# Gated cross-attention with residual, then normalised sign-weight feed-forward with clipping

A Trainium2 kernel in raw Bass, and a series of changes to it. Each change is traced through the code, then its result is given.

The kernel splits 16 batches into G = 8 groups of GB = 2 and runs a software pipeline over the groups, with the last group L = 7 finished separately, batch by batch. The tensor engine transposes inputs, projects keys and values, forms scores, applies the attention weights and runs the feed-forward matmuls, all into eight PSUM banks that are reused for several purposes. The scalar engine empties banks and computes the exponentials. The vector engine computes statistics, masked minima, residuals and scaled outputs, and gpsimd handles reciprocal roots, mask terms, biases and part of the clipping. SBUF scratch tiles alternate between two slots by `g % 2`, and explicit semaphores, many of them counted per group or per batch, order the hand-overs between engines and DMA queues.

## The inputs

The reference program's inputs, by name, type and shape:

~~~text
x: float32 [16, 128, 256]
ctx_1024: float32 [16, 128, 256]
mask_BxS2_bk0: bool [16, 128]
g_xattn: float32 [1]
g_ffn: float32 [1]
L0_xattn_Wq: float32 [256, 256]
L0_xattn_bq: float32 [256]
L0_xattn_Wk: float32 [256, 256]
L0_xattn_bk: float32 [256]
L0_xattn_Wo: float32 [256, 256]
L0_xattn_bo: float32 [256]
L0_ffn_weights: float32 [256, 256]
L0_ffn_scale: float32 [256]
L0_ffn_bias: float32 [256]
~~~

## The kernel

This version passes the check below.

~~~python
from contextlib import ExitStack
import concourse.bass as bass
from concourse import mybir
ALU = mybir.AluOpType
ACT = mybir.ActivationFunctionType
AX = mybir.AxisListType
F32 = mybir.dt.float32
F32R = mybir.dt.float32r
U8 = mybir.dt.uint8
P = 128
WARM_UP = 18
EPS = 1e-5
CLIP = 100.0
MASKED = 3.0e38
CEILING = 1.5e38
def gated_xattn_ffn(nc, x, ctx, mask, g_xattn, g_ffn, wq, bq, wk, bk, wo, bo, w_ffn, scale_ffn, bias_ffn, out):
    B, S, D = x.shape
    assert S == P and ctx.shape[1] == P
    DC = D // P
    GB = 2
    G = B // GB
    T = GB * P
    L = G - 1
    x_rows = x.rearrange("b s d -> s b d")
    ctx_rows = ctx.rearrange("b s d -> s b d")
    out_rows = out.rearrange("b s d -> s b d")
    with ExitStack() as stack:
        def sb(name, shape, dt=F32):
            return stack.enter_context(nc.sbuf_tensor(name, shape, dt))
        def sem(name):
            return stack.enter_context(nc.semaphore(name))
        def bank(name):
            return stack.enter_context(nc.psum_tensor(name, [P, 512], F32))
        xT_bank, cT_bank, k_bank, z_bank = bank("ps_xT"), bank("ps_cT"), bank("ps_K"), bank("ps_Z")
        s_banks, o_bank, f_bank = [bank("ps_S0"), bank("ps_S1")], bank("ps_O"), bank("ps_F")
        by_chunk = lambda b: b[:, :].rearrange("p (c t) -> p c t", c=DC)
        by_row = lambda b: b[:, :].rearrange("p (b d) -> p b d", b=GB)
        ps_xT, ps_cT, ps_K = by_chunk(xT_bank), by_chunk(cT_bank), by_chunk(k_bank)
        ps_Z, ps_O, ps_F = by_row(z_bank), by_row(o_bank), by_row(f_bank)
        ps_wT = by_chunk(f_bank)
        last_O, last_F = [ps_O[:, 0], k_bank[:, 0:D]], [ps_F[:, 0], z_bank[:, 0:D]]
        last_x1T = [ps_xT[:, :, 0:P], ps_cT[:, :, P:2 * P]]
        ps_S = [s[:, 0:P] for s in s_banks]
        ps_PT = [s[:, P:2 * P] for s in s_banks]
        x_sb, ctx_sb = sb("x_sb", [P, B, D]), sb("ctx_sb", [P, B, D])
        xb_sb, x1_sb, out_sb = sb("xb_sb", [P, B, D]), sb("x1_sb", [P, B, D]), sb("out_sb", [P, B, D])
        xn = sb("xn", [P, B, D])
        mask_u8, mask_add = sb("mask_u8", [P, B, P], U8), sb("mask_add", [P, B, P])
        bn_x, bn_1 = sb("bn_x", [P, B, 6]), sb("bn_1", [P, B, 6])
        mv_x, mv_1 = sb("mv_x", [P, B, 2]), sb("mv_1", [P, B, 2])
        ve_x, ve_1 = sb("ve_x", [P, B]), sb("ve_1", [P, B])
        mr_x, nmr_x = sb("mr_x", [P, B]), sb("nmr_x", [P, B])
        rstd_x, rstd_1 = sb("rstd_x", [P, B]), sb("rstd_1", [P, B])
        smin, psum_p, recip_p = sb("smin", [P, B]), sb("psum_p", [P, B]), sb("recip_p", [P, B])
        xT = sb("xT", [P, 2, DC, T])
        cT_hi, cT_lo = sb("cT_hi", [P, 2, DC, T], F32R), sb("cT_lo", [P, 2, DC, T], F32R)
        K_sb = sb("K_sb", [P, 2, DC, T])
        Z_sb = sb("Z_sb", [P, 2, GB, D])
        t_sb, p_sb, PT_sb = sb("t_sb", [P, 2, GB, P]), sb("p_sb", [P, 2, GB, P]), sb("PT_sb", [P, 2, GB, P])
        x1T_hi, x1T_lo = sb("x1T_hi", [P, 2, DC, T], F32R), sb("x1T_lo", [P, 2, DC, T], F32R)
        y_scaled, y_biased, y_clip = (sb(n, [P, 2, GB, D]) for n in ("y_scaled", "y_biased", "y_clip"))
        wq_sb, wk_sb, wo_sb = sb("wq_sb", [P, DC, D]), sb("wk_sb", [P, DC, D]), sb("wo_sb", [P, DC, D])
        wq_neg = sb("wq_neg", [P, DC, D])
        w_sb, w_sign2, w_mid = sb("w_sb", [P, DC, D]), sb("w_sign2", [P, DC, D]), sb("w_mid", [P, DC, D])
        wqk_hi, wqk_lo = sb("wqk_hi", [P, DC, D], F32R), sb("wqk_lo", [P, DC, D], F32R)
        woT_hi, woT_lo = sb("woT_hi", [P, DC, D], F32R), sb("woT_lo", [P, DC, D], F32R)
        wT = sb("wT", [P, DC, D], F32R)
        wq_sum, wq_off, w_sum, w_mean = (sb(n, [P, DC]) for n in ("wq_sum", "wq_off", "w_sum", "w_mean"))
        vec_rows = sb("vec_rows", [2 * DC, P])
        bq_mean, bk_col, u_col = sb("bq_mean", [P, DC]), sb("bk_col", [P, DC]), sb("u_col", [P, DC])
        bo_sb, bo_g = sb("bo_sb", [P, D]), sb("bo_g", [P, D])
        scale_sb, scale_g = sb("scale_sb", [P, D]), sb("scale_g", [P, D])
        bias_sb, bias_g = sb("bias_sb", [P, 1, D]), sb("bias_g", [P, 1, D])
        gates, tanh_g = sb("gates", [P, 2]), sb("tanh_g", [P, 2])
        lim_pos, lim = sb("lim_pos", [P, 1]), sb("lim", [P, 2])
        ident, minus_half = sb("ident", [P, P]), sb("minus_half", [P, GB])
        ps_vec, ps_u = o_bank[:, 0:2 * DC], o_bank[:, 16:16 + DC]
        x_loaded, ctx_loaded = [sem(f"x_loaded{g}") for g in range(G)], [sem(f"ctx_loaded{g}") for g in range(G)]
        wq_loaded, wk_loaded, vecs_loaded, wo_loaded, w_loaded = (
            sem(n) for n in ("wq_loaded", "wk_loaded", "vecs_loaded", "wo_loaded", "w_loaded"))
        gates_loaded, bo_loaded, scale_loaded, bias_loaded, mask_loaded, stored = (
            sem(n) for n in ("gates_loaded", "bo_loaded", "scale_loaded", "bias_loaded", "mask_loaded", "stored"))
        zeroed, ident_ready, half_ready, mask_ready, tanh_ready = (
            sem(n) for n in ("zeroed", "ident_ready", "half_ready", "mask_ready", "tanh_ready"))
        bo_g_ready, affine_ready, lim_pos_ready, lim_ready = (
            sem(n) for n in ("bo_g_ready", "affine_ready", "lim_pos_ready", "lim_ready"))
        wq_sum_ready, ps_vec_ready, bq_ready, bk_ready, wq_off_ready, wq_neg_ready = (
            sem(n) for n in ("wq_sum_ready", "ps_vec_ready", "bq_ready", "bk_ready", "wq_off_ready", "wq_neg_ready"))
        ps_wqk_ready, wqk_hi_ready, wqk_lo_ready, ps_u_ready, u_ready = (
            sem(n) for n in ("ps_wqk_ready", "wqk_hi_ready", "wqk_lo_ready", "ps_u_ready", "u_ready"))
        ps_woT_ready, woT_hi_ready, woT_lo_ready = (sem(n) for n in ("ps_woT_ready", "woT_hi_ready", "woT_lo_ready"))
        sign2_ready, w_sum_ready, w_mean_ready, w_mid_ready, ps_wT_ready, wT_ready = (
            sem(n) for n in ("sign2_ready", "w_sum_ready", "w_mean_ready", "w_mid_ready", "ps_wT_ready", "wT_ready"))
        xT_prod, cT_prod, K_prod, Z_prod, S_prod, PT_prod, O_prod, x1T_prod, F_prod = (
            sem(n) for n in ("xT_prod", "cT_prod", "K_prod", "Z_prod", "S_prod", "PT_prod", "O_prod", "x1T_prod", "F_prod"))
        bn_x_done, mv_x_done, ve_x_done, rstd_x_done, mr_x_done, nmr_x_done, xn_done, xb_done = (
            sem(n) for n in ("bn_x_done", "mv_x_done", "ve_x_done", "rstd_x_done", "mr_x_done", "nmr_x_done", "xn_done",
                             "xb_done"))
        bn_1_done, mv_1_done, ve_1_done, rstd_1_done = (
            sem(n) for n in ("bn_1_done", "mv_1_done", "ve_1_done", "rstd_1_done"))
        xT_done, cT_hi_done, cT_lo_done, K_done, Z_done = (
            sem(n) for n in ("xT_done", "cT_hi_done", "cT_lo_done", "K_done", "Z_done"))
        t_done, p_done, PT_done, recip_done, x1_done = (
            sem(n) for n in ("t_done", "p_done", "PT_done", "recip_done", "x1_done"))
        x1T_hi_done, x1T_lo_done, scaled_done, biased_done, clip_done, out_done, pool_clip_done, pool_out_done = (
            sem(n) for n in ("x1T_hi_done", "x1T_lo_done", "scaled_done", "biased_done", "clip_done", "out_done",
                             "pool_clip_done", "pool_out_done"))
        rows = lambda g: slice(g * GB, (g + 1) * GB)
        block = stack.enter_context(nc.Block())
        @block.sync
        def _(sp):
            def load_x(g):
                sp.dma_start(x_sb[:, rows(g), :], x_rows[:, rows(g), :]).then_inc(x_loaded[g], 16)
            def load_ctx(g):
                sp.dma_start(ctx_sb[:, rows(g), :], ctx_rows[:, rows(g), :]).then_inc(ctx_loaded[g], 16)
            sp.dma_start(wq_sb[:], wq.rearrange("(c p) d -> p c d", p=P)).then_inc(wq_loaded, 16)
            load_ctx(0)
            load_x(0)
            load_x(1)
            load_ctx(1)
            sp.dma_start(mask_u8[:], mask.rearrange("(o b) k -> o b k", o=1).to_broadcast([P, B, P])
                         ).then_inc(mask_loaded, 16)
            sp.dma_start(w_sb[:], w_ffn.rearrange("(c p) d -> p c d", p=P)).then_inc(w_loaded, 16)
            sp.dma_start(bo_sb[:], bo.rearrange("(o d) -> o d", o=1).to_broadcast([P, D])).then_inc(bo_loaded, 16)
            sp.dma_start(scale_sb[:], scale_ffn.rearrange("(o d) -> o d", o=1).to_broadcast([P, D])
                         ).then_inc(scale_loaded, 16)
            sp.dma_start(bias_sb[:, 0, :], bias_ffn.rearrange("(o d) -> o d", o=1).to_broadcast([P, D])
                         ).then_inc(bias_loaded, 16)
            for g in range(2, G):
                load_x(g)
                load_ctx(g)
            for g in range(L - 1):
                sp.wait_ge(out_done, g + 1)
                sp.dma_start(out_rows[:, rows(g), :], out_sb[:, rows(g), :]).then_inc(stored, 16)
            sp.wait_ge(pool_out_done, GB)
            sp.dma_start(out_rows[:, rows(L - 1), :], out_sb[:, rows(L - 1), :]).then_inc(stored, 16)
            for b in range(GB):
                sp.wait_ge(out_done, L - 1 + b + 1)
                sp.dma_start(out_rows[:, L * GB + b, :], out_sb[:, L * GB + b, :]).then_inc(stored, 16)
            sp.wait_ge(stored, 16 * (G + 1))
        @block.scalar
        def _(act):
            act.dma_start(wk_sb[:], wk.rearrange("(c p) d -> p c d", p=P)).then_inc(wk_loaded, 16)
            for k, v in enumerate((bq, bk)):
                act.dma_start(vec_rows[k * DC:(k + 1) * DC, :], v.rearrange("(c p) -> c p", p=P)).then_inc(vecs_loaded, 16)
            act.dma_start(wo_sb[:], wo.rearrange("(c p) d -> p c d", p=P)).then_inc(wo_loaded, 16)
            def evict_cT_hi(g):
                act.wait_ge(cT_prod, g + 1)
                nc.scalar.copy(cT_hi[:, g % 2], ps_cT).then_inc(cT_hi_done, 1)
            def normalise_x(g):
                act.wait_ge(nmr_x_done, g + 1)
                for b in range(GB):
                    r = g * GB + b
                    nc.scalar.activation(xn[:, r], x_sb[:, r], ACT.Identity, scale=rstd_x[:, r:r + 1],
                                         bias=nmr_x[:, r:r + 1]).then_inc(xn_done, 1)
            def evict_xT(g):
                act.wait_ge(xT_prod, g + 1)
                nc.scalar.copy(xT[:, g % 2], ps_xT).then_inc(xT_done, 1)
            def evict_K(g):
                act.wait_ge(K_prod, g + 1)
                for m in range(DC):
                    nc.scalar.activation(K_sb[:, g % 2, m], ps_K[:, m], ACT.Identity, bias=u_col[:, m:m + 1]
                                         ).then_inc(K_done, 1)
            def evict_Z(g):
                act.wait_ge(Z_prod, g + 1)
                nc.scalar.copy(Z_sb[:, g % 2], ps_Z).then_inc(Z_done, 1)
            def exp(g):
                for b in range(GB):
                    r = g * GB + b
                    act.wait_ge(t_done, r + 1)
                    nc.scalar.activation(p_sb[:, g % 2, b], t_sb[:, g % 2, b], ACT.Exp, scale=-1.0,
                                         bias=smin[:, r:r + 1], accum_out=psum_p[:, r:r + 1]).then_inc(p_done, 1)
            def evict_PT(g):
                for b in range(GB):
                    act.wait_ge(PT_prod, GB * g + b + 1)
                    nc.scalar.copy(PT_sb[:, g % 2, b], ps_PT[b]).then_inc(PT_done, 1)
            def evict_x1T_hi(g):
                act.wait_ge(x1T_prod, g + 1)
                nc.scalar.copy(x1T_hi[:, g % 2], ps_xT).then_inc(x1T_hi_done, 1)
            def evict_last_x1T_hi(b):
                act.wait_ge(x1T_prod, L + b + 1)
                nc.scalar.copy(x1T_hi[:, L % 2, :, b * P:(b + 1) * P], last_x1T[b]).then_inc(x1T_hi_done, 1)
            evict_cT_hi(0)
            act.wait_ge(gates_loaded, 32)
            nc.scalar.activation(tanh_g[:], gates[:], ACT.Tanh).then_inc(tanh_ready, 1)
            act.wait_ge(ps_wqk_ready, 1)
            nc.scalar.copy(wqk_hi[:], ps_K).then_inc(wqk_hi_ready, 1)
            act.wait_ge(ps_woT_ready, 1)
            act.wait_ge(tanh_ready, 1)
            nc.scalar.activation(woT_hi[:], by_chunk(z_bank), ACT.Identity, scale=tanh_g[:, 0:1]).then_inc(woT_hi_ready, 1)
            normalise_x(0)
            act.wait_ge(u_ready, 1)
            evict_K(0)
            evict_xT(0)
            evict_Z(0)
            for i in range(G + 1):
                if 1 <= i < G:
                    evict_K(i)
                if 1 <= i < G:
                    evict_x1T_hi(i - 1)
                elif i == G:
                    for b in range(GB):
                        evict_last_x1T_hi(b)
                if i + 1 < G:
                    normalise_x(i + 1)
                if 1 <= i < G:
                    evict_Z(i)
                if i < G:
                    exp(i)
                if i + 1 < G:
                    evict_cT_hi(i + 1)
                if i == 0:
                    act.wait_ge(ps_wT_ready, 1)
                    nc.scalar.copy(wT[:], ps_wT).then_inc(wT_ready, 1)
                if i < G:
                    evict_PT(i)
                if i + 1 < G:
                    evict_xT(i + 1)
        @block.gpsimd
        def _(pool):
            nc.gpsimd.memset(ident[:], 0.0).then_inc(zeroed, 1)
            nc.gpsimd.memset(minus_half[:], -0.5).then_inc(half_ready, 1)
            pool.wait_ge(zeroed, 1)
            nc.gpsimd.affine_select(out=ident[:], in_=ident[:], compare_op=ALU.not_equal, fill=1.0, base=0,
                                    pattern=[[-1, P]], channel_multiplier=1).then_inc(ident_ready, 1)
            for k, v in enumerate((g_xattn, g_ffn)):
                pool.dma_start(gates[:, k:k + 1], v.rearrange("(o d) -> o d", o=1).to_broadcast([P, 1])
                               ).then_inc(gates_loaded, 16)
            def norm_of_x(g):
                pool.wait_ge(mv_x_done, GB * (g + 1))
                nc.gpsimd.tensor_scalar(ve_x[:, rows(g)], mv_x[:, rows(g), 1], EPS, None, ALU.add).then_inc(ve_x_done, 1)
                pool.wait_ge(ve_x_done, g + 1)
                nc.gpsimd.tensor_tensor(rstd_x[:, rows(g)], ve_x[:, rows(g)], minus_half[:], ALU.pow).then_inc(rstd_x_done, 1)
                pool.wait_ge(rstd_x_done, g + 1)
                nc.gpsimd.tensor_tensor(mr_x[:, rows(g)], mv_x[:, rows(g), 0], rstd_x[:, rows(g)], ALU.mult).then_inc(mr_x_done, 1)
                pool.wait_ge(mr_x_done, g + 1)
                nc.gpsimd.tensor_scalar(nmr_x[:, rows(g)], mr_x[:, rows(g)], -1.0, 1.0, ALU.mult, ALU.add
                                        ).then_inc(nmr_x_done, 1)
            def rstd_of_x1(g):
                pool.wait_ge(mv_1_done, GB * (g + 1))
                nc.gpsimd.tensor_scalar(ve_1[:, rows(g)], mv_1[:, rows(g), 1], EPS, None, ALU.add).then_inc(ve_1_done, 1)
                pool.wait_ge(ve_1_done, g + 1)
                nc.gpsimd.tensor_tensor(rstd_1[:, rows(g)], ve_1[:, rows(g)], minus_half[:], ALU.pow).then_inc(rstd_1_done, 1)
            def rstd_of_last_x1(b):
                r = L * GB + b
                pool.wait_ge(mv_1_done, r + 1)
                nc.gpsimd.tensor_scalar(ve_1[:, r:r + 1], mv_1[:, r:r + 1, 1], EPS, None, ALU.add).then_inc(ve_1_done, 1)
                pool.wait_ge(ve_1_done, L + b + 1)
                nc.gpsimd.tensor_tensor(rstd_1[:, r:r + 1], ve_1[:, r:r + 1], minus_half[:, 0:1], ALU.pow
                                        ).then_inc(rstd_1_done, 1)
            def clip_and_add(g):
                for b in range(GB):
                    pool.wait_ge(biased_done, GB * g + b + 1)
                    nc.gpsimd.tensor_scalar(y_clip[:, g % 2, b], y_biased[:, g % 2, b], lim[:, 0:1], lim[:, 1:2],
                                            ALU.min, ALU.max).then_inc(pool_clip_done, 1)
                for b in range(GB):
                    pool.wait_ge(pool_clip_done, b + 1)
                    nc.gpsimd.tensor_tensor(out_sb[:, GB * g + b], y_clip[:, g % 2, b], x1_sb[:, GB * g + b], ALU.add
                                            ).then_inc(pool_out_done, 1)
            def mask_terms(g):
                nc.gpsimd.tensor_scalar(mask_add[:, rows(g)], mask_u8[:, rows(g)], MASKED, 1.0, ALU.mult, ALU.mult
                                        ).then_inc(mask_ready, 1)
            def add_bo(g):
                for b in range(GB):
                    r = g * GB + b
                    nc.gpsimd.tensor_tensor(xb_sb[:, r], x_sb[:, r], bo_g[:], ALU.add).then_inc(xb_done, 1)
            def add_bias(g):
                for b in range(GB):
                    pool.wait_ge(scaled_done, GB * g + b + 1)
                    nc.gpsimd.tensor_tensor(y_biased[:, g % 2, b], y_scaled[:, g % 2, b], bias_g[:, 0], ALU.add
                                            ).then_inc(biased_done, 1)
            pool.wait_ge(half_ready, 1)
            norm_of_x(0)
            pool.wait_ge(mask_loaded, 16)
            mask_terms(0)
            norm_of_x(1)
            pool.wait_ge(tanh_ready, 1)
            pool.wait_ge(bo_loaded, 16)
            nc.gpsimd.tensor_scalar(bo_g[:], bo_sb[:], tanh_g[:, 0:1], 1.0, ALU.mult, ALU.mult).then_inc(bo_g_ready, 1)
            pool.wait_ge(bo_g_ready, 1)
            add_bo(0)
            pool.wait_ge(scale_loaded, 16)
            nc.gpsimd.tensor_scalar(scale_g[:], scale_sb[:], tanh_g[:, 1:2], 1.0, ALU.mult, ALU.mult
                                    ).then_inc(affine_ready, 1)
            pool.wait_ge(bias_loaded, 16)
            nc.gpsimd.tensor_scalar(bias_g[:, 0], bias_sb[:, 0], tanh_g[:, 1:2], 1.0, ALU.mult, ALU.mult
                                    ).then_inc(affine_ready, 1)
            nc.gpsimd.tensor_scalar(lim_pos[:], tanh_g[:, 1:2], CLIP, 1.0, ALU.mult, ALU.mult).then_inc(lim_pos_ready, 1)
            pool.wait_ge(lim_pos_ready, 1)
            nc.gpsimd.tensor_scalar(lim[:, 0:1], tanh_g[:, 1:2], -CLIP, lim_pos[:], ALU.mult, ALU.max).then_inc(lim_ready, 1)
            nc.gpsimd.tensor_scalar(lim[:, 1:2], tanh_g[:, 1:2], -CLIP, lim_pos[:], ALU.mult, ALU.min).then_inc(lim_ready, 1)
            pool.wait_ge(affine_ready, 2)
            for i in range(G + 1):
                if i >= 2:
                    add_bias(i - 2)
                if 1 <= i < G:
                    rstd_of_x1(i - 1)
                elif i == G:
                    for b in range(GB):
                        rstd_of_last_x1(b)
                    pool.wait_ge(lim_ready, 2)
                    clip_and_add(L - 1)
                if i + 1 < G:
                    mask_terms(i + 1)
                    add_bo(i + 1)
                if i + 2 < G:
                    norm_of_x(i + 2)
        @block.vector
        def _(dve):
            def stats_x(g):
                dve.wait_ge(x_loaded[g], 16)
                for b in range(GB):
                    nc.vector.bn_stats(bn_x[:, g * GB + b], x_sb[:, g * GB + b]).then_inc(bn_x_done, 1)
                for b in range(GB):
                    dve.wait_ge(bn_x_done, GB * g + b + 1)
                    nc.vector.bn_aggr(mv_x[:, g * GB + b], bn_x[:, g * GB + b]).then_inc(mv_x_done, 1)
            def stats_x1(g):
                for b in range(GB):
                    dve.wait_ge(x1_done, GB * g + b + 1)
                    nc.vector.bn_stats(bn_1[:, g * GB + b], x1_sb[:, g * GB + b]).then_inc(bn_1_done, 1)
                for b in range(GB):
                    dve.wait_ge(bn_1_done, GB * g + b + 1)
                    nc.vector.bn_aggr(mv_1[:, g * GB + b], bn_1[:, g * GB + b]).then_inc(mv_1_done, 1)
            def split_cT(g):
                dve.wait_ge(cT_hi_done, g + 1)
                nc.vector.tensor_tensor(cT_lo[:, g % 2], ps_cT, cT_hi[:, g % 2].bitcast(F32), ALU.subtract
                                        ).then_inc(cT_lo_done, 1)
            def split_x1T(g):
                dve.wait_ge(x1T_hi_done, g + 1)
                nc.vector.tensor_tensor(x1T_lo[:, g % 2], ps_xT, x1T_hi[:, g % 2].bitcast(F32), ALU.subtract
                                        ).then_inc(x1T_lo_done, 1)
            def mask_and_min(g):
                dve.wait_ge(mask_ready, g + 1)
                for b in range(GB):
                    r = g * GB + b
                    dve.wait_ge(S_prod, r + 1)
                    nc.vector.tensor_tensor_reduce(t_sb[:, g % 2, b], ps_S[b], mask_add[:, r], 1.0, CEILING,
                                                   ALU.add, ALU.min, smin[:, r:r + 1]).then_inc(t_done, 1)
            def residual(g):
                dve.wait_ge(p_done, GB * (g + 1))
                nc.vector.reciprocal(recip_p[:, rows(g)], psum_p[:, rows(g)]).then_inc(recip_done, 1)
                dve.wait_ge(recip_done, g + 1)
                dve.wait_ge(xb_done, GB * (g + 1))
                dve.wait_ge(O_prod, g + 1)
                for b in range(GB):
                    r = g * GB + b
                    nc.vector.scalar_tensor_tensor(out=x1_sb[:, r], in0=ps_O[:, b], scalar=recip_p[:, r:r + 1],
                                                   in1=xb_sb[:, r], op0=ALU.mult, op1=ALU.add).then_inc(x1_done, 1)
            def last_x1(b):
                r = L * GB + b
                dve.wait_ge(p_done, r + 1)
                nc.vector.reciprocal(recip_p[:, r:r + 1], psum_p[:, r:r + 1]).then_inc(recip_done, 1)
                dve.wait_ge(recip_done, L + b + 1)
                dve.wait_ge(xb_done, r + 1)
                dve.wait_ge(O_prod, L + b + 1)
                nc.vector.scalar_tensor_tensor(out=x1_sb[:, r], in0=last_O[b], scalar=recip_p[:, r:r + 1],
                                               in1=xb_sb[:, r], op0=ALU.mult, op1=ALU.add).then_inc(x1_done, 1)
                dve.wait_ge(x1_done, r + 1)
                nc.vector.bn_stats(bn_1[:, r], x1_sb[:, r]).then_inc(bn_1_done, 1)
                dve.wait_ge(bn_1_done, r + 1)
                nc.vector.bn_aggr(mv_1[:, r], bn_1[:, r]).then_inc(mv_1_done, 1)
            def split_last_x1T(b):
                dve.wait_ge(x1T_hi_done, L + b + 1)
                t = slice(b * P, (b + 1) * P)
                nc.vector.tensor_tensor(x1T_lo[:, L % 2, :, t], last_x1T[b], x1T_hi[:, L % 2, :, t].bitcast(F32),
                                        ALU.subtract).then_inc(x1T_lo_done, 1)
            def last_y(b):
                r = L * GB + b
                dve.wait_ge(rstd_1_done, L + b + 1)
                dve.wait_ge(F_prod, L + b + 1)
                nc.vector.scalar_tensor_tensor(out=y_scaled[:, L % 2, b], in0=last_F[b], scalar=rstd_1[:, r:r + 1],
                                               in1=scale_g[:], op0=ALU.mult, op1=ALU.mult).then_inc(scaled_done, 1)
                dve.wait_ge(scaled_done, r + 1)
                nc.vector.tensor_tensor(y_biased[:, L % 2, b], y_scaled[:, L % 2, b], bias_g[:, 0], ALU.add
                                        ).then_inc(biased_done, 1)
                dve.wait_ge(biased_done, r + 1)
                nc.vector.tensor_scalar(y_clip[:, L % 2, b], y_biased[:, L % 2, b], lim[:, 0:1], lim[:, 1:2],
                                        ALU.min, ALU.max).then_inc(clip_done, 1)
                dve.wait_ge(clip_done, L - 1 + b + 1)
                nc.vector.tensor_tensor(out_sb[:, r], y_clip[:, L % 2, b], x1_sb[:, r], ALU.add).then_inc(out_done, 1)
            def scale_y(g):
                if g == 0:
                    dve.wait_ge(affine_ready, 1)
                dve.wait_ge(rstd_1_done, g + 1)
                dve.wait_ge(F_prod, g + 1)
                for b in range(GB):
                    r = g * GB + b
                    nc.vector.scalar_tensor_tensor(out=y_scaled[:, g % 2, b], in0=ps_F[:, b], scalar=rstd_1[:, r:r + 1],
                                                   in1=scale_g[:], op0=ALU.mult, op1=ALU.mult).then_inc(scaled_done, 1)
            def clip_and_add(g):
                if g == 0:
                    dve.wait_ge(lim_ready, 2)
                dve.wait_ge(biased_done, GB * (g + 1))
                nc.vector.tensor_scalar(y_clip[:, g % 2], y_biased[:, g % 2], lim[:, 0:1], lim[:, 1:2], ALU.min, ALU.max
                                        ).then_inc(clip_done, 1)
                dve.wait_ge(clip_done, g + 1)
                nc.vector.tensor_tensor(out_sb[:, rows(g)], y_clip[:, g % 2], x1_sb[:, rows(g)], ALU.add
                                        ).then_inc(out_done, 1)
            dve.wait_ge(wq_loaded, 16)
            nc.vector.tensor_reduce(wq_sum[:], wq_sb[:], AX.X, ALU.add).then_inc(wq_sum_ready, 1)
            dve.wait_ge(ps_vec_ready, 1)
            nc.vector.tensor_scalar(bq_mean[:], ps_vec[:, 0:DC], 1.0 / D, None, ALU.mult).then_inc(bq_ready, 1)
            nc.vector.tensor_copy(bk_col[:], ps_vec[:, DC:2 * DC]).then_inc(bk_ready, 1)
            dve.wait_ge(bq_ready, 1)
            dve.wait_ge(wq_sum_ready, 1)
            nc.vector.scalar_tensor_tensor(out=wq_off[:], in0=wq_sum[:], scalar=1.0 / D, in1=bq_mean[:],
                                           op0=ALU.mult, op1=ALU.subtract).then_inc(wq_off_ready, 1)
            dve.wait_ge(wq_off_ready, 1)
            for c in range(DC):
                nc.vector.tensor_scalar(wq_neg[:, c], wq_sb[:, c], -1.0, wq_off[:, c:c + 1], ALU.mult, ALU.add
                                        ).then_inc(wq_neg_ready, 1)
            split_cT(0)
            stats_x(0)
            dve.wait_ge(wqk_hi_ready, 1)
            nc.vector.tensor_tensor(wqk_lo[:], ps_K, wqk_hi[:].bitcast(F32), ALU.subtract).then_inc(wqk_lo_ready, 1)
            dve.wait_ge(woT_hi_ready, 1)
            nc.vector.scalar_tensor_tensor(out=woT_lo[:], in0=by_chunk(z_bank), scalar=tanh_g[:, 0:1],
                                           in1=woT_hi[:].bitcast(F32), op0=ALU.mult, op1=ALU.subtract
                                           ).then_inc(woT_lo_ready, 1)
            dve.wait_ge(ps_u_ready, 1)
            nc.vector.tensor_copy(u_col[:], ps_u).then_inc(u_ready, 1)
            stats_x(1)
            dve.wait_ge(w_loaded, 16)
            nc.vector.tensor_scalar(w_sign2[:], w_sb[:], 0.0, 2.0, ALU.is_ge, ALU.mult).then_inc(sign2_ready, 1)
            dve.wait_ge(sign2_ready, 1)
            nc.vector.tensor_reduce(w_sum[:], w_sign2[:], AX.X, ALU.add).then_inc(w_sum_ready, 1)
            dve.wait_ge(w_sum_ready, 1)
            nc.vector.tensor_scalar(w_mean[:], w_sum[:], 1.0 / D, None, ALU.mult).then_inc(w_mean_ready, 1)
            dve.wait_ge(w_mean_ready, 1)
            for c in range(DC):
                nc.vector.tensor_scalar(w_mid[:, c], w_sign2[:, c], w_mean[:, c:c + 1], None, ALU.subtract
                                        ).then_inc(w_mid_ready, 1)
            for i in range(G):
                if i >= 1:
                    residual(i - 1)
                    stats_x1(i - 1)
                if i + 2 < G:
                    stats_x(i + 2)
                if i >= 1:
                    split_x1T(i - 1)
                if i < G:
                    mask_and_min(i)
                if i >= 2:
                    clip_and_add(i - 2)
                if i + 1 < G:
                    split_cT(i + 1)
                if i >= 1:
                    scale_y(i - 1)
            for b in range(GB):
                last_x1(b)
            for b in range(GB):
                split_last_x1T(b)
            for b in range(GB):
                last_y(b)
        @block.tensor
        def _(pe):
            def transposes(dst, src):
                for b in range(GB):
                    for c in range(DC):
                        last = nc.tensor.transpose(dst[:, c, b * P:(b + 1) * P], src[:, b, c * P:(c + 1) * P], ident[:])
                return last
            def accumulate(dst, pairs):
                for n, (lhsT, rhs) in enumerate(pairs):
                    last = nc.tensor.matmul(dst, lhsT, rhs, start=(n == 0), stop=(n == len(pairs) - 1))
                return last
            def transpose_x(g):
                pe.wait_ge(xn_done, GB * (g + 1))
                if g >= 2:
                    pe.wait_ge(x1T_lo_done, g - 1)
                elif g == 1:
                    pe.wait_ge(xT_done, 1)
                transposes(ps_xT, xn[:, rows(g)]).then_inc(xT_prod, 1)
            def transpose_ctx(g):
                pe.wait_ge(ctx_loaded[g], 16)
                if g >= 1:
                    pe.wait_ge(cT_lo_done, g)
                transposes(ps_cT, ctx_sb[:, rows(g)]).then_inc(cT_prod, 1)
            def transpose_x1(g):
                pe.wait_ge(x1_done, GB * (g + 1))
                pe.wait_ge(xT_done, min(g + 2, G))
                transposes(ps_xT, x1_sb[:, rows(g)]).then_inc(x1T_prod, 1)
            def project_K(g):
                pe.wait_ge(cT_lo_done, g + 1)
                if g >= 1:
                    pe.wait_ge(K_done, DC * g)
                else:
                    pe.wait_ge(wqk_lo_ready, 1)
                for m in range(DC):
                    pairs = []
                    for c in range(DC):
                        w_hi, w_lo = (w[:, c, m * P:(m + 1) * P] for w in (wqk_hi, wqk_lo))
                        pairs += [(w_hi, cT_hi[:, g % 2, c]), (w_hi, cT_lo[:, g % 2, c]), (w_lo, cT_hi[:, g % 2, c])]
                    last = accumulate(ps_K[:, m], pairs)
                last.then_inc(K_prod, 1)
            def project_Z(g, batches=range(GB)):
                pe.wait_ge(cT_lo_done, g + 1)
                if g >= 1:
                    pe.wait_ge(Z_done, g)
                else:
                    pe.wait_ge(woT_lo_ready, 1)
                for b in batches:
                    pairs = []
                    for c in range(DC):
                        c_hi, c_lo = (t[:, g % 2, c, b * P:(b + 1) * P] for t in (cT_hi, cT_lo))
                        pairs += [(c_hi, woT_hi[:, c]), (c_hi, woT_lo[:, c]), (c_lo, woT_hi[:, c])]
                    last = accumulate(ps_Z[:, b], pairs)
                if GB - 1 in batches:
                    last.then_inc(Z_prod, 1)
            def scores(g):
                pe.wait_ge(xT_done, g + 1)
                pe.wait_ge(K_done, DC * (g + 1))
                for b in range(GB):
                    if g >= 1:
                        pe.wait_ge(PT_done, GB * (g - 1) + b + 1)
                    accumulate(ps_S[b], [(xT[:, g % 2, c, b * P:(b + 1) * P], K_sb[:, g % 2, c, b * P:(b + 1) * P])
                                         for c in range(DC)]).then_inc(S_prod, 1)
            def transpose_p(g):
                for b in range(GB):
                    pe.wait_ge(p_done, GB * g + b + 1)
                    nc.tensor.transpose(ps_PT[b], p_sb[:, g % 2, b], ident[:]).then_inc(PT_prod, 1)
            def attend(g):
                pe.wait_ge(Z_done, g + 1)
                if g >= 1:
                    pe.wait_ge(x1_done, GB * g)
                for b in range(GB):
                    pe.wait_ge(PT_done, GB * g + b + 1)
                    last = nc.tensor.matmul(ps_O[:, b], PT_sb[:, g % 2, b], Z_sb[:, g % 2, b], start=True, stop=True)
                last.then_inc(O_prod, 1)
            def ffn(g):
                pe.wait_ge(x1T_lo_done, g + 1)
                if g >= 1:
                    pe.wait_ge(scaled_done, GB * g)
                else:
                    pe.wait_ge(wT_ready, 1)
                for b in range(GB):
                    pairs = []
                    for c in range(DC):
                        pairs += [(t[:, g % 2, c, b * P:(b + 1) * P], wT[:, c]) for t in (x1T_hi, x1T_lo)]
                    last = accumulate(ps_F[:, b], pairs)
                last.then_inc(F_prod, 1)
            def finish_last():
                for b in range(GB):
                    pe.wait_ge(p_done, GB * L + b + 1)
                    nc.tensor.transpose(ps_PT[b], p_sb[:, L % 2, b], ident[:]).then_inc(PT_prod, 1)
                pe.wait_ge(Z_done, G)
                pe.wait_ge(x1_done, GB * L)
                for b in range(GB):
                    pe.wait_ge(PT_done, GB * L + b + 1)
                    nc.tensor.matmul(last_O[b], PT_sb[:, L % 2, b], Z_sb[:, L % 2, b], start=True, stop=True
                                     ).then_inc(O_prod, 1)
                for b in range(GB):
                    pe.wait_ge(x1_done, GB * L + b + 1)
                    if b == 0:
                        pe.wait_ge(x1T_lo_done, L)
                    for c in range(DC):
                        last = nc.tensor.transpose(last_x1T[b][:, c], x1_sb[:, GB * L + b, c * P:(c + 1) * P], ident[:])
                    last.then_inc(x1T_prod, 1)
                pe.wait_ge(scaled_done, GB * L)
                for b in range(GB):
                    pe.wait_ge(x1T_lo_done, L + b + 1)
                    pairs = []
                    for c in range(DC):
                        pairs += [(t[:, L % 2, c, b * P:(b + 1) * P], wT[:, c]) for t in (x1T_hi, x1T_lo)]
                    accumulate(last_F[b], pairs).then_inc(F_prod, 1)
            pe.wait_ge(ident_ready, 1)
            for _ in range(WARM_UP):
                nc.tensor.transpose(f_bank[:, 0:P], ident[:], ident[:])
            pe.wait_ge(vecs_loaded, 32)
            nc.tensor.transpose(ps_vec, vec_rows[:], ident[0:2 * DC, 0:2 * DC]).then_inc(ps_vec_ready, 1)
            transpose_ctx(0)
            pe.wait_ge(wk_loaded, 16)
            pe.wait_ge(wq_neg_ready, DC)
            for m in range(DC):
                last = accumulate(ps_K[:, m], [(wk_sb[:, e, m * P:(m + 1) * P], wq_neg[:, e]) for e in range(DC)])
            last.then_inc(ps_wqk_ready, 1)
            pe.wait_ge(wo_loaded, 16)
            transposes(by_chunk(z_bank), wo_sb).then_inc(ps_woT_ready, 1)
            pe.wait_ge(bk_ready, 1)
            for m in range(DC):
                last = accumulate(ps_u[:, m:m + 1], [(wq_neg[:, e, m * P:(m + 1) * P], bk_col[:, e:e + 1])
                                                     for e in range(DC)])
            last.then_inc(ps_u_ready, 1)
            project_K(0)
            transpose_x(0)
            project_Z(0)
            for i in range(L):
                if i >= 1:
                    project_K(i)
                if i >= 1:
                    transpose_x1(i - 1)
                if i >= 1:
                    project_Z(i)
                if i < G:
                    scores(i)
                if i + 1 < G:
                    transpose_ctx(i + 1)
                if i >= 1:
                    ffn(i - 1)
                else:
                    pe.wait_ge(w_mid_ready, DC)
                    transposes(ps_wT, w_mid).then_inc(ps_wT_ready, 1)
                if i < G:
                    transpose_p(i)
                if i + 1 < G:
                    transpose_x(i + 1)
                if i < G:
                    attend(i)
            project_K(L)
            transpose_x1(L - 1)
            project_Z(L, [0])
            scores(L)
            project_Z(L, [1])
            ffn(L - 1)
            finish_last()
_INS = ['x', 'ctx_1024', 'mask_BxS2_bk0', 'g_xattn', 'g_ffn', 'L0_xattn_Wq', 'L0_xattn_bq', 'L0_xattn_Wk', 'L0_xattn_bk',
        'L0_xattn_Wo', 'L0_xattn_bo', 'L0_ffn_weights', 'L0_ffn_scale', 'L0_ffn_bias']
_OUTS = [((16, 128, 256), 'float32')]
def kernel(**inputs):
    import numpy as _np
    import concourse.bacc as _bacc
    from concourse import mybir as _mybir
    from concourse.bass_utils import run_bass_kernel_spmd as _run
    nc = _bacc.Bacc("TRN2", target_bir_lowering=False, num_devices=1)
    arrays, args = {}, []
    for name in _INS:
        a = _np.ascontiguousarray(inputs[name])
        arrays[f"in_{name}_dram"] = a
        args.append(nc.dram_tensor(f"in_{name}_dram", a.shape, _mybir.dt.from_np(a.dtype), kind="ExternalInput").ap())
    for i, (shape, dtype) in enumerate(_OUTS):
        dt = _mybir.dt.from_np(_np.dtype(dtype))
        args.append(nc.dram_tensor(f"out_{i}_dram", shape, dt, kind="ExternalOutput").ap())
    gated_xattn_ffn(nc, *args)
    r = _run(nc, [arrays], core_ids=[0])
    got = tuple(r.results[0][f"out_{i}_dram"] for i in range(len(_OUTS)))
    return got[0]
~~~

## The check

Each version is built for the chip and then run in the instruction-level simulator with its race detector on. The run must end, and the outputs must be finite and agree with the reference within bounds. A version can fail by a data race (a PSUM bank conflict among them), a semaphore race, a deadlock, NaN or inf, wrong values, a read of memory that it has not written, or a refusal by the build. The simulator fills memory that was never written with NaN and refuses most reads of bytes that still belong to an earlier tile.

## Change 1, to the kernel above

~~~diff
--- before.py
+++ after.py
@@ -102,9 +102,9 @@
             sem(n) for n in ("xT_done", "cT_hi_done", "cT_lo_done", "K_done", "Z_done"))
         t_done, p_done, PT_done, recip_done, x1_done = (
             sem(n) for n in ("t_done", "p_done", "PT_done", "recip_done", "x1_done"))
-        x1T_hi_done, x1T_lo_done, scaled_done, biased_done, clip_done, out_done, pool_clip_done, pool_out_done = (
+        x1T_hi_done, x1T_lo_done, scaled_done, biased_done, clip_done, out_done, pool_clip_done, pool_out_done, pool_biased_done = (
             sem(n) for n in ("x1T_hi_done", "x1T_lo_done", "scaled_done", "biased_done", "clip_done", "out_done",
-                             "pool_clip_done", "pool_out_done"))
+                             "pool_clip_done", "pool_out_done", "pool_biased_done"))
         rows = lambda g: slice(g * GB, (g + 1) * GB)
         block = stack.enter_context(nc.Block())
         @block.sync
@@ -538,24 +538,31 @@
                         pairs += [(t[:, g % 2, c, b * P:(b + 1) * P], wT[:, c]) for t in (x1T_hi, x1T_lo)]
                     last = accumulate(ps_F[:, b], pairs)
                 last.then_inc(F_prod, 1)
+            def fill(dst, n):
+                for _ in range(n):
+                    nc.tensor.matmul(dst, ident[:], ident[:], start=True, stop=True)
             def finish_last():
+                fill(last_O[1][:, 0:P], 2)
                 for b in range(GB):
                     pe.wait_ge(p_done, GB * L + b + 1)
                     nc.tensor.transpose(ps_PT[b], p_sb[:, L % 2, b], ident[:]).then_inc(PT_prod, 1)
                 pe.wait_ge(Z_done, G)
                 pe.wait_ge(x1_done, GB * L)
+                fill(last_O[0][:, 0:P], 1)
                 for b in range(GB):
                     pe.wait_ge(PT_done, GB * L + b + 1)
                     nc.tensor.matmul(last_O[b], PT_sb[:, L % 2, b], Z_sb[:, L % 2, b], start=True, stop=True
                                      ).then_inc(O_prod, 1)
                 for b in range(GB):
-                    pe.wait_ge(x1_done, GB * L + b + 1)
                     if b == 0:
                         pe.wait_ge(x1T_lo_done, L)
+                        fill(last_x1T[0][:, 0], 2)
+                    pe.wait_ge(x1_done, GB * L + b + 1)
                     for c in range(DC):
                         last = nc.tensor.transpose(last_x1T[b][:, c], x1_sb[:, GB * L + b, c * P:(c + 1) * P], ident[:])
                     last.then_inc(x1T_prod, 1)
                 pe.wait_ge(scaled_done, GB * L)
+                fill(last_F[0][:, 0:P], 3)
                 for b in range(GB):
                     pe.wait_ge(x1T_lo_done, L + b + 1)
                     pairs = []
@@ -590,21 +597,16 @@
                     transpose_x1(i - 1)
                 if i >= 1:
                     project_Z(i)
-                if i < G:
-                    scores(i)
-                if i + 1 < G:
-                    transpose_ctx(i + 1)
+                scores(i)
+                transpose_ctx(i + 1)
                 if i >= 1:
                     ffn(i - 1)
                 else:
                     pe.wait_ge(w_mid_ready, DC)
                     transposes(ps_wT, w_mid).then_inc(ps_wT_ready, 1)
-                if i < G:
-                    transpose_p(i)
-                if i + 1 < G:
-                    transpose_x(i + 1)
-                if i < G:
-                    attend(i)
+                transpose_p(i)
+                transpose_x(i + 1)
+                attend(i)
             project_K(L)
             transpose_x1(L - 1)
             project_Z(L, [0])
~~~

The change declares a semaphore `pool_biased_done`, adds a `fill` helper that issues identity matmuls at four points of `finish_last`, moves an `x1_done` wait behind one of them, and drops the `i < G` guards from the tensor loop. Two things are to be checked: whether every earlier reader of each bank that `fill` writes has finished by then, and whether the dropped guards are true for every `i` in `range(L)`.

`last_O[1]` is `k_bank`, which `evict_K` reads, adding DC = 2 to `K_done` for each of 8 groups. `scores(L)` stands earlier on the tensor queue and waits for `DC * (g + 1)` = 16, so all those reads are over; the weight split's reads ended before `wqk_lo_ready`, awaited in `project_K(0)`.

The second fill writes `o_bank` behind `pe.wait_ge(x1_done, GB * L)`, 14, everything `residual(0)` to `residual(6)` add; the set-up reads of `ps_vec` and `ps_u` stand earlier on the same vector queue. The third writes `xT_bank` behind `x1T_lo_done` at 7, all seven `split_x1T` calls, each itself behind `x1T_hi_done`; `transpose_x1(6)` had already waited for 8 `xT_done`. The fourth writes `f_bank` behind `scaled_done` at 14, seven `scale_y` calls, and `ffn(0)` waited for `wT_ready`. So every earlier reader has finished. The transposes of `x1_sb` still follow their `x1_done` wait.

In `range(L)`, i runs from 0 to 6. With G = 8, `i < G` and `i + 1 < G`, at most 7, are always true, so the tensor loop issues the same instructions. No instruction uses `pool_biased_done`.

Verdict: it passes the check.

Result: the version passed the check.

## Change 2, to the kernel above

~~~diff
--- before.py
+++ after.py
@@ -393,7 +393,7 @@
                 dve.wait_ge(biased_done, GB * (g + 1))
                 nc.vector.tensor_scalar(y_clip[:, g % 2], y_biased[:, g % 2], lim[:, 0:1], lim[:, 1:2], ALU.min, ALU.max
                                         ).then_inc(clip_done, 1)
-                dve.wait_ge(clip_done, g + 1)
+                dve.wait_ge(clip_done, g + 1 if g < L - 2 else g)
                 nc.vector.tensor_tensor(out_sb[:, rows(g)], y_clip[:, g % 2], x1_sb[:, rows(g)], ALU.add
                                         ).then_inc(out_done, 1)
             dve.wait_ge(wq_loaded, 16)
@@ -440,7 +440,7 @@
                     split_x1T(i - 1)
                 if i < G:
                     mask_and_min(i)
-                if i >= 2:
+                if 2 <= i < L:
                     clip_and_add(i - 2)
                 if i + 1 < G:
                     split_cT(i + 1)
~~~

The change lowers the `clip_done` wait in the vector engine's `clip_and_add` to `g` for groups from `L - 2` on, and restricts its call in the loop to `2 <= i < L`. Two things are to be checked: whether `out_done` and `clip_done` reach every count that the sync engine and `last_y` wait for, and whether `clip_and_add` is run on some engine for every group before the last.

G is 8 and L is 7, so the loop now calls `clip_and_add` for i = 2 to 6, groups 0 to 4. All lie below L - 2 = 5, so the altered wait still asks for `g + 1`, and `clip_done` and `out_done` leave the loop at 5 each.

`last_y(0)` issues its clip, which raises `clip_done` to 6, and then meets `dve.wait_ge(clip_done, L - 1 + b + 1)`, which asks for 7. The only increment left is the clip of `last_y(1)`, behind this wait on the same in-order queue, so the vector engine waits for itself. The sync engine, at g = 5, waits for `out_done` of 6 and has 5; the next increment is the add of `last_y(0)`, behind the blocked wait. Gpsimd's own `clip_and_add` raises only `pool_clip_done` and `pool_out_done`.

On gpsimd, `clip_and_add(L - 1)` covers group 6 alone, so no engine handles group 5. That second fault leaves rows 10 and 11 of `out_sb` unwritten, but their store sits behind the wait for 6, so the deadlock comes first.

Verdict: it deadlocks.

Result: the version deadlocked.

~~~text
DeadlockException: Deadlock detected!
simulate(): machine quiescent with 6 timeline(s) still parked — deadlock:
  Core 0: DVE waits for an instruction of its own.
  Core 0: DVE is stuck at I-814 (TensorTensor, kernel.py:380): clip_done (Sem191) is 6 and must be >= 7. DVE I-821 (TensorScalarPtr, kernel.py:377) would add 1, but comes 4 instructions after this wait, on the same engine.
  Core 0: SP is stuck at I-85 (DMACopy, kernel.py:134): out_done (Sem192) is 5 and must be >= 6. DVE I-814 (TensorTensor, kernel.py:380) would add 1, but DVE is stuck at it; 1 more instruction would add to it.
  Core 0: PE is stuck at I-1467 (EventSemaphore, just after kernel.py:464): barrier_Pool_Activation_PE_DVE_SP_release (Sem97) is 0 and must be >= 1. PL I-1474 (EventSemaphore) would add 4, but comes 1 instruction after I-1473, where PL is stuck.
[cut]
~~~

## Change 3, to the kernel above

~~~diff
--- before.py
+++ after.py
@@ -538,24 +538,31 @@
                         pairs += [(t[:, g % 2, c, b * P:(b + 1) * P], wT[:, c]) for t in (x1T_hi, x1T_lo)]
                     last = accumulate(ps_F[:, b], pairs)
                 last.then_inc(F_prod, 1)
+            def fill(dst, n):
+                for _ in range(n):
+                    nc.tensor.matmul(dst, ident[:], ident[:], start=True, stop=True)
             def finish_last():
+                fill(last_O[1][:, 0:P], 2)
                 for b in range(GB):
                     pe.wait_ge(p_done, GB * L + b + 1)
                     nc.tensor.transpose(ps_PT[b], p_sb[:, L % 2, b], ident[:]).then_inc(PT_prod, 1)
                 pe.wait_ge(Z_done, G)
                 pe.wait_ge(x1_done, GB * L)
+                fill(last_O[0][:, 0:P], 1)
                 for b in range(GB):
                     pe.wait_ge(PT_done, GB * L + b + 1)
                     nc.tensor.matmul(last_O[b], PT_sb[:, L % 2, b], Z_sb[:, L % 2, b], start=True, stop=True
                                      ).then_inc(O_prod, 1)
                 for b in range(GB):
-                    pe.wait_ge(x1_done, GB * L + b + 1)
                     if b == 0:
                         pe.wait_ge(x1T_lo_done, L)
+                        fill(last_x1T[0][:, 0], 2)
+                    pe.wait_ge(x1_done, GB * L + b + 1)
                     for c in range(DC):
                         last = nc.tensor.transpose(last_x1T[b][:, c], x1_sb[:, GB * L + b, c * P:(c + 1) * P], ident[:])
                     last.then_inc(x1T_prod, 1)
                 pe.wait_ge(scaled_done, GB * L)
+                fill(last_F[0][:, 0:P], 3)
                 for b in range(GB):
                     pe.wait_ge(x1T_lo_done, L + b + 1)
                     pairs = []
~~~

The change adds a `fill` helper of identity matmuls, calls it at four points of `finish_last`, first on `last_O[1]` ahead of the `p_done` wait, and moves the `x1_done` wait behind the third call. Two things are to be checked: whether `evict_K(L)` has finished reading `k_bank` before the fill of `last_O[1]`, and whether the waits before the other fills cover all readers of their banks.

`last_O[1]` is `k_bank[:, 0:D]`. The scalar engine calls `evict_K` for groups 0 to 7, and each call adds DC = 2 to `K_done`, 16 in all. `scores(L)` waits for `DC * (g + 1)` with g = 7, which is 16, and it precedes `finish_last` on the tensor queue. Both reads of `evict_K(L)` have therefore finished before the fill. The next reader, `last_x1(1)`, waits for `O_prod` of 9, raised by a later matmul with `start=True` that overwrites the filled columns.

The second fill writes `o_bank` after `pe.wait_ge(x1_done, GB * L)`: 14 is the total of seven `residual` calls, the readers of `ps_O`, and the set-up reads of `ps_vec` and `ps_u` stand earlier on the same vector queue. The third writes `xT_bank` after `x1T_lo_done` reaches 7, one per `split_x1T`, each of which followed the scalar copy through `x1T_hi_done`; `evict_xT(7)` was covered by `xT_done` of 8 in `transpose_x1(6)`. The fourth writes `f_bank` after `scaled_done` reaches 14, two per `scale_y`, with the `wT` copy covered by `ffn(0)`. The moved `x1_done` wait still precedes the transposes that read `x1_sb`.

Verdict: it passes the check.

Result: the version passed the check.

## Change 4, on top of change 1

~~~diff
--- before.py
+++ after.py
@@ -129,11 +129,12 @@
             for g in range(2, G):
                 load_x(g)
                 load_ctx(g)
-            for g in range(L - 1):
-                sp.wait_ge(out_done, g + 1)
+            for g in range(L):
+                if g == L - 2:
+                    sp.wait_ge(pool_out_done, GB)
+                else:
+                    sp.wait_ge(out_done, g + 1 if g < L - 2 else g)
                 sp.dma_start(out_rows[:, rows(g), :], out_sb[:, rows(g), :]).then_inc(stored, 16)
-            sp.wait_ge(pool_out_done, GB)
-            sp.dma_start(out_rows[:, rows(L - 1), :], out_sb[:, rows(L - 1), :]).then_inc(stored, 16)
             for b in range(GB):
                 sp.wait_ge(out_done, L - 1 + b + 1)
                 sp.dma_start(out_rows[:, L * GB + b, :], out_sb[:, L * GB + b, :]).then_inc(stored, 16)
@@ -248,6 +249,10 @@
                 pool.wait_ge(ve_1_done, L + b + 1)
                 nc.gpsimd.tensor_tensor(rstd_1[:, r:r + 1], ve_1[:, r:r + 1], minus_half[:, 0:1], ALU.pow
                                         ).then_inc(rstd_1_done, 1)
+            def add_last_bias(b):
+                pool.wait_ge(scaled_done, GB * L + b + 1)
+                nc.gpsimd.tensor_tensor(y_biased[:, L % 2, b], y_scaled[:, L % 2, b], bias_g[:, 0], ALU.add
+                                        ).then_inc(pool_biased_done, 1)
             def clip_and_add(g):
                 for b in range(GB):
                     pool.wait_ge(biased_done, GB * g + b + 1)
@@ -295,11 +300,13 @@
                     add_bias(i - 2)
                 if 1 <= i < G:
                     rstd_of_x1(i - 1)
+                    if i == L:
+                        pool.wait_ge(lim_ready, 2)
+                        clip_and_add(L - 2)
                 elif i == G:
                     for b in range(GB):
                         rstd_of_last_x1(b)
-                    pool.wait_ge(lim_ready, 2)
-                    clip_and_add(L - 1)
+                    add_last_bias(1)
                 if i + 1 < G:
                     mask_terms(i + 1)
                     add_bo(i + 1)
@@ -355,8 +362,12 @@
                 dve.wait_ge(O_prod, L + b + 1)
                 nc.vector.scalar_tensor_tensor(out=x1_sb[:, r], in0=last_O[b], scalar=recip_p[:, r:r + 1],
                                                in1=xb_sb[:, r], op0=ALU.mult, op1=ALU.add).then_inc(x1_done, 1)
+            def stats_last_x1(b):
+                r = L * GB + b
                 dve.wait_ge(x1_done, r + 1)
                 nc.vector.bn_stats(bn_1[:, r], x1_sb[:, r]).then_inc(bn_1_done, 1)
+            def aggregate_last_x1(b):
+                r = L * GB + b
                 dve.wait_ge(bn_1_done, r + 1)
                 nc.vector.bn_aggr(mv_1[:, r], bn_1[:, r]).then_inc(mv_1_done, 1)
             def split_last_x1T(b):
@@ -364,16 +375,18 @@
                 t = slice(b * P, (b + 1) * P)
                 nc.vector.tensor_tensor(x1T_lo[:, L % 2, :, t], last_x1T[b], x1T_hi[:, L % 2, :, t].bitcast(F32),
                                         ALU.subtract).then_inc(x1T_lo_done, 1)
-            def last_y(b):
+            def scale_last_y(b):
                 r = L * GB + b
                 dve.wait_ge(rstd_1_done, L + b + 1)
                 dve.wait_ge(F_prod, L + b + 1)
                 nc.vector.scalar_tensor_tensor(out=y_scaled[:, L % 2, b], in0=last_F[b], scalar=rstd_1[:, r:r + 1],
                                                in1=scale_g[:], op0=ALU.mult, op1=ALU.mult).then_inc(scaled_done, 1)
-                dve.wait_ge(scaled_done, r + 1)
-                nc.vector.tensor_tensor(y_biased[:, L % 2, b], y_scaled[:, L % 2, b], bias_g[:, 0], ALU.add
-                                        ).then_inc(biased_done, 1)
-                dve.wait_ge(biased_done, r + 1)
+            def clip_and_add_last(b):
+                r = L * GB + b
+                if b == 0:
+                    dve.wait_ge(biased_done, r + 1)
+                else:
+                    dve.wait_ge(pool_biased_done, 1)
                 nc.vector.tensor_scalar(y_clip[:, L % 2, b], y_biased[:, L % 2, b], lim[:, 0:1], lim[:, 1:2],
                                         ALU.min, ALU.max).then_inc(clip_done, 1)
                 dve.wait_ge(clip_done, L - 1 + b + 1)
@@ -393,7 +406,7 @@
                 dve.wait_ge(biased_done, GB * (g + 1))
                 nc.vector.tensor_scalar(y_clip[:, g % 2], y_biased[:, g % 2], lim[:, 0:1], lim[:, 1:2], ALU.min, ALU.max
                                         ).then_inc(clip_done, 1)
-                dve.wait_ge(clip_done, g + 1)
+                dve.wait_ge(clip_done, g + 1 if g < L - 2 else g)
                 nc.vector.tensor_tensor(out_sb[:, rows(g)], y_clip[:, g % 2], x1_sb[:, rows(g)], ALU.add
                                         ).then_inc(out_done, 1)
             dve.wait_ge(wq_loaded, 16)
@@ -440,7 +453,7 @@
                     split_x1T(i - 1)
                 if i < G:
                     mask_and_min(i)
-                if i >= 2:
+                if 2 <= i < L:
                     clip_and_add(i - 2)
                 if i + 1 < G:
                     split_cT(i + 1)
@@ -448,10 +461,20 @@
                     scale_y(i - 1)
             for b in range(GB):
                 last_x1(b)
+            stats_last_x1(0)
+            aggregate_last_x1(0)
+            stats_last_x1(1)
+            split_last_x1T(0)
+            aggregate_last_x1(1)
+            split_last_x1T(1)
+            clip_and_add(L - 1)
             for b in range(GB):
-                split_last_x1T(b)
+                scale_last_y(b)
+            dve.wait_ge(scaled_done, GB * L + 1)
+            nc.vector.tensor_tensor(y_biased[:, L % 2, 0], y_scaled[:, L % 2, 0], bias_g[:, 0], ALU.add
+                                    ).then_inc(biased_done, 1)
             for b in range(GB):
-                last_y(b)
+                clip_and_add_last(b)
         @block.tensor
         def _(pe):
             def transposes(dst, src):
@@ -554,15 +577,13 @@
                     nc.tensor.matmul(last_O[b], PT_sb[:, L % 2, b], Z_sb[:, L % 2, b], start=True, stop=True
                                      ).then_inc(O_prod, 1)
                 for b in range(GB):
+                    pe.wait_ge(x1_done, GB * L + b + 1)
                     if b == 0:
                         pe.wait_ge(x1T_lo_done, L)
-                        fill(last_x1T[0][:, 0], 2)
-                    pe.wait_ge(x1_done, GB * L + b + 1)
                     for c in range(DC):
                         last = nc.tensor.transpose(last_x1T[b][:, c], x1_sb[:, GB * L + b, c * P:(c + 1) * P], ident[:])
                     last.then_inc(x1T_prod, 1)
                 pe.wait_ge(scaled_done, GB * L)
-                fill(last_F[0][:, 0:P], 3)
                 for b in range(GB):
                     pe.wait_ge(x1T_lo_done, L + b + 1)
                     pairs = []
~~~

The change moves group `L - 2`'s clip and add to gpsimd and group `L - 1`'s to the vector engine, splits and reorders the last group's steps, gives gpsimd one last bias add, and removes two fills. Two things are to be checked: whether gpsimd's reads of `y_biased` and `y_clip` for group `L - 2` precede the last group's writes there, and whether `clip_done` and `out_done` counts match their waits.

Group 5 = L - 2 and group 7 = L share slot 1. Gpsimd runs `clip_and_add(L - 2)` at i = 7, ahead of `add_bias(6)` at i = 8. The vector engine's `clip_and_add(L - 1)` waits for `biased_done` of 14, raised by that `add_bias(6)`. The Trainium skill's TensorE page describes GPSIMD as strict FIFO per core, and its GPSIMD page has an instruction complete only when all eight cores are done, so 14 means that group 5's clips and adds are over. Every last-group write by the vector engine to `y_scaled`, `y_biased` and `y_clip` comes later in its queue. Gpsimd's own `add_last_bias(1)` follows its wait for `pool_clip_done` of 2. The reads precede the writes.

On the vector engine, groups 0 to 4 bring `clip_done` and `out_done` to 5. Group 6 raises `clip_done` to 6 and waits for g = 6; the last two batches wait for 7 and 8 after their own clips. `out_done` likewise passes 6, 7 and 8, as the sync engine expects, while group 5 uses `pool_out_done` of 2. Stores number 7 + 2 = 9, matching `16 * (G + 1)`.

Verdict: it passes the check.

Result: the version passed the check.
